# A change to a kernel

A Trainium2 kernel in raw Bass. Each change is traced through the code before it is run; then its result is given, and at the end why.

## The inputs

From the reference program:

~~~python
kernel_name = 'mk_recurrent_d1_jaxref_r4_3ddf59'
~~~

The reference program's inputs, by name, type and shape:

~~~text
L0_attn_hidden_states: float32 [4, 1024, 256]
L0_attn_attn_norm_w: float32 [256]
L0_attn_Wq: float32 [256, 1024]
L0_attn_Wk: float32 [256, 1024]
L0_attn_Wv: float32 [256, 1024]
L0_attn_Wo: float32 [1024, 256]
L0_attn_attn_out_norm_w: float32 [128]
L0_attn_mlp_norm_w: float32 [256]
L0_attn_Wgate: float32 [256, 1024]
L0_attn_Wup: float32 [256, 1024]
L0_attn_Wdown: float32 [1024, 256]
L0_ffn_w_gate: float32 [704, 256]
L0_ffn_w_up: float32 [704, 256]
L0_ffn_w_down: float32 [256, 704]
~~~

## The kernel

This version passes the check below. Parts that the changes do not touch are left out, as marked.

~~~python
from contextlib import ExitStack
import concourse.bass as bass
from concourse import mybir
ALU = mybir.AluOpType
ACT = mybir.ActivationFunctionType
AX_X = mybir.AxisListType.X
F32 = mybir.dt.float32
F32R = mybir.dt.float32r
U32 = mybir.dt.uint32
I32 = mybir.dt.int32
P = 128
BANK = 512
QUAD = 32
QUADS = P // QUAD
# ... lines 15 to 19 left out
HI, LO = 0, 1
PRODUCTS = ((HI, HI), (HI, LO), (LO, HI))
# ... lines 22 to 42 left out
def build(nc, x, attn_w, Wq, Wk, Wv, Wo, out_w, mlp_w, Wgate, Wup, Wdown, w_gate, w_up, w_down, out):
    batches, tokens, D = x.shape
    HD = Wq.shape[1]
    H = HD // P
    KD = D // P
# ... lines 48 to 50 left out
    T4 = -(-N4 // P)
    N4P = T4 * P
    HALF4 = N4 // 2
    G4 = N4 // FP4_GROUP
    CH = BANK // P
    TB = CH * P
    HALVES = tokens // TB
    BLOCKS = batches * HALVES
    STEPS = HALVES * H
    assert HALVES == 2 and H == 8 and CH == 4 and KD == 2 and FT == 2 * CH
    ROW = D + 1
    GX = D // FP4_GROUP
    WCOLS = KD * HD
    NET4 = N4 * D
    PIECE4 = NET4 // (HALVES * P)
    assert batches == 4 and PIECE4 * HALVES * P == NET4 and PIECE4 % FP4_GROUP == 0 and PIECE4 <= CH * D
    PIECE = INTER // batches
# ... lines 68 to 72 left out
    kept_xq = nc.dram_tensor("kept_xq", (BLOCKS, P, CH, D), F32).ap()
# ... lines 74 to 77 left out
    with ctx:
        def sb(name, shape, dt):
            return ctx.enter_context(nc.sbuf_tensor(name, shape, dt))
        def sem(name):
            return ctx.enter_context(nc.semaphore(name))
# ... lines 83 to 95 left out
        wdown4 = r_o[:, 0:2 * T4 * D].rearrange("p (a f n) -> p a f n", a=2, f=T4)
# ... lines 97 to 103 left out
        hqT = hid_r.cut(2, T4, P)
# ... lines 105 to 114 left out
        x_in = one.cut(CH, D)
        v_sb = one.cut(2, CH, BANK)
        xn = one.cut(2, CH, D)
        h_sb = one.cut(CH, D)
# ... lines 119 to 123 left out
        attn = one.cut(CH, P)
# ... lines 125 to 128 left out
        x2 = one.cut(CH, ROW)
# ... lines 130 to 132 left out
        v_at = CH * D
# ... lines 134 to 139 left out
        small = one.cut(12, CH)
        xq_new = one.cut(CH * D)
# ... lines 142 to 144 left out
        grid = h_sb.rearrange("p c d -> p (c d)")
        leaving = one.cut(QUADS, 2, CH * QUAD)
        arriving = r_gate4[:, 0:2 * TB].bitcast(F32).rearrange("p (a i x) -> p a i x", a=QUADS, i=2)
        gu_piece = xq_new[:, 0:2 * PIECE].rearrange("p (i n) -> p i n", i=2)
        k_perm, o_perm = (leaving[:, :, i, :].rearrange("p a (c e) -> p c a e", c=CH) for i in range(2))
        k_landed, o_landed = (arriving[:, :, i, :].rearrange("p a (c e) -> p c a e", c=CH) for i in range(2))
        o_plain = leaving[:, :, 1, :]
        assert CH == QUADS
        two = Arena(work, WORK)
        raw_gate4, raw_up4 = (two.cut(T4, D) for _ in range(2))
        xq = two.cut(CH, D)
        x2a = two.cut(CH, ROW)
        raw_down4 = [two.cut(N4P)]
        two.at = v_at + 2 * CH * BANK + CH * D
# ... lines 159 to 163 left out
        xb = two.cut(CH, D)
        res = two.cut(CH, D)
        h2 = two.cut(CH, D)
        g4 = two.cut(CH, D)
# ... lines 168 to 173 left out
        assert two.at <= 2 * T4 * D and v_at + 2 * CH * BANK + CH * D >= 2 * T4 * D + CH * (D + ROW) + N4P
        ps = ctx.enter_context(nc.psum_tensor("ps", [P, 8, BANK], F32))
# ... lines 176 to 180 left out
                    a, b = b, a
                done = pe.matmul(out_ap, a, b, start=first and n == 0, stop=last and n == 2,
                                 skip_group_check=skip)
            return done
        B_Q, B_K, B_V, B_SCORE, B_STATE, B_O, B_Y = 0, 1, 2, 3, 4, 5, 6
        B_TURN = B_V
# ... lines 187 to 192 stand in the diff
        w_parts = [(1, 0, FIRST), (0, 0, FIRST), (2, 0, BANK), (1, FIRST, HD), (0, FIRST, HD), (3, 0, D), (2, BANK, HD)]
        projections = ((Wq, wq), (Wk, wk), (Wv, wv), (Wo, wo))
        w_loaded = [sem(f"weight_part{i}_loaded") for i in range(len(w_parts))]
        w_hi, w_ready = sem("weight_hi_done"), sem("weight_ready")
        gu_loaded, gu_hi, gu_ready = sem("wgate_up_loaded"), sem("wgate_up_hi"), sem("wgate_up_ready")
# ... lines 198 to 204 stand in the diff
        q_done, q_ready = sem("q_done"), sem("q_ready")
        k_done, k_ready = sem("k_done"), sem("k_ready")
        v_done, v_ready = sem("v_done"), sem("v_ready")
        k_perm_ready, k_tok_ready = sem("k_perm_ready"), sem("k_tok_ready")
        leaving_clear, moved_out, moved_in = sem("leaving_clear"), sem("moved_out"), sem("moved_in")
        oT_ready, k_turned = sem("oT_ready"), sem("k_turned")
# ... lines 211 to 215 left out
        y_done, x2_summed, x2_sq_ready = sem("y_done"), sem("x2_summed"), sem("x2_sq_ready")
        x2_root_ready, x2_ready, x2_stored = sem("x2_root_ready"), sem("x2_ready"), sem("x2_stored")
        attn_cleared = sem("attn_cleared")
# ... lines 219 to 226 left out
        LNA, LNR = 0, 1
        OA, OR, OS, RO = 2, 3, 4, 5
        XA, XR, XS = 6, 7, 8
        HR = 9
# ... lines 231 to 234 left out
        B_GATE, B_UP, B_MLP, B_GATE4, B_UP4, B_TURN4, B_OUT4 = 0, 1, 2, 4, 5, 6, 7
# ... lines 236 to 246 left out
        h4_turned, hq_hi, hqT_ready = sem("h4_turned"), sem("hq_hi"), sem("hqT_ready")
        out4_done, g4_ready = sem("out4_done"), sem("g4_ready")
# ... lines 249 to 252 left out
        TURN_BANKS = (B_GATE4, B_UP4, B_GATE, B_UP)
        FIRST4 = min(T4, CH)
        FULL4, REST4 = N4 // P, N4 % P
        assert REST4 * 2 == P
        FIRST_TURN_BANKS = (B_TURN, B_O, B_Y, B_Y + 1)
        DOWN4_BANKS = (B_Q, B_Y)
        W4_BANKS = (B_Q, B_SCORE)
        def turned4(i, k):
            bank = (W4_BANKS if i < 2 else DOWN4_BANKS)[k]
            both = ps[:, bank:bank + 2, :].rearrange("p a b -> p (a b)")
            return both[:, 0:N4] if i < 2 else both[:, 0:N4P].rearrange("p (f n) -> p f n", n=P)
        def split4(i, part, k):
            return (wgate4, wup4)[i][:, part, k, :] if i < 2 else wdown4[:, part, :, k * P:(k + 1) * P]
        with nc.Block() as block:
            @block.sync
            def _(sp):
                sp.dma_start(x_in, x_blocks[0]).then_inc(x_loaded, 16)
                for i, (n, c0, c1) in enumerate(w_parts):
                    w = projections[n][0].rearrange("(k p) n -> p k n", p=P)
                    sp.dma_start(raw_w[n][:, :, c0:c1], w[:, :, c0:c1]).then_inc(w_loaded[i], 16)
# ... lines 273 to 277 left out
                sp.wait_ge(xn_ready, 1)
                sp.dma_start(x_in, x_blocks[1]).then_inc(x_loaded, 16)
                def exchange(value, o=None, turned_o=None, again=True):
                    if not again:
                        sp.wait_ge(leaving_clear, 1)
# ... lines 283 to 288 left out
                    if o is not None:
                        sp.wait_ge(o_norm_ready, o)
                        sp.sem_inc(passed_sp, 1)
                    sp.dma_start(moved.rearrange("b p x -> p b x"), leaving.rearrange("p b i x -> p b (i x)"))\
                      .then_inc(moved_out, 16)
                    if again:
                        sp.wait_ge(k_tok_ready, value - 1)
                        sp.sem_inc(passed_sp, 1)
                    if turned_o is not None:
# ... lines 298 to 304 left out
                def attention_transfers(b, j, first, final):
# ... lines 306 to 308 left out
                    if not (final and j >= STEPS - LAG):
                        exchange(t0 + j + 2, t0 + j if not first or j else None,
                                 t0 + j - 1 if not first or j >= LAG else None)
# ... lines 312 to 315 left out
                        sp.sem_inc(passed_sp, 1)
                        for i, w in enumerate((Wgate, Wup)):
                            sp.dma_start(gu_piece[:, i, :], w[s * P:(s + 1) * P, bass.ds(b * PIECE, PIECE)])\
                              .then_inc(gu_loaded, 16)
                    if h == 2 and not first and not final:
                        sp.wait_ge(piece_ready, n)
# ... lines 322 to 327 stand in the diff
                        sp.wait_ge(xn_ready, n + 2)
                        sp.sem_inc(passed_sp, 1)
                        sp.dma_start(x_in, x_blocks[n + 2]).then_inc(x_loaded, 16)
                    if h == 4:
                        sp.wait_ge(x2_ready, n + 1)
                        sp.sem_inc(passed_sp, 1)
                        sp.dma_start(kept[(n + BLOCKS - 1) % BLOCKS], x2).then_inc(x2_stored, 16)
# ... lines 335 to 338 left out
                    if final and j == STEPS - CH + 1:
                        sp.wait_ge(piece_stored, 16 * (BLOCKS - HALVES) + 16)
                        sp.wait_ge(o_done, b * STEPS + STEPS - CH)
                        for i, raw in enumerate((raw_gate4, raw_up4)):
                            w = quant4[i * NET4:(i + 1) * NET4].rearrange("(r d) -> r d", d=D)
                            sp.dma_start(raw[:, 0:FULL4, :], w[0:FULL4 * P].rearrange("(k p) n -> p k n", p=P))\
                              .then_inc(w4_loaded[i], 16)
                            sp.dma_start(raw[0:REST4, FULL4, :], w[FULL4 * P:N4]).then_inc(w4_loaded[i], 16)
# ... lines 347 to 354 stand in the diff
                        attention_transfers(b + 1, j, False, False)
                for j in range(ROLL, STEPS):
                    attention_transfers(batches - 1, j, False, True)
                for k in range(D // P):
                    rows = quant4[2 * NET4 + k * P * N4:2 * NET4 + (k + 1) * P * N4].rearrange("(p n) -> p n", n=N4)
                    sp.dma_start(raw_down4[k][:, 0:N4], rows).then_inc(down4_loaded, 16)
# ... lines 361 to 364 left out
                sp.wait_ge(o_done, batches * STEPS)
# ... lines 366 to 371 left out
                sp.dma_start(kept[BLOCKS - 1], x2).then_inc(x2_stored, 16)
# ... lines 373 to 380 left out
                with sp.Fori(0, BLOCKS - 1) as n:
# ... lines 382 to 395 left out
            def _(pool):
                pool.memset(ident[:, :], 0.0).then_inc(s_const, 1)
                pool.memset(causal[:, :, :], 1.0).then_inc(s_const, 1)
                pool.memset(eps[:, :], EPS).then_inc(s_const, 1)
                pool.memset(leaving[:, :, 1, :], 0.0).then_inc(leaving_clear, 1)
                pool.wait_ge(s_const, 3)
                pool.affine_select(out=ident[:, :], in_=ident[:, :], compare_op=ALU.not_equal, fill=1.0,
# ... lines 403 to 417 stand in the diff
                pool.memset(raw_up4[REST4:P, FULL4, :], 0.0).then_inc(pads_clear, 1)
                pool.wait_ge(wdown_hi, 1)
                pool.tensor_tensor(wdown[:, LO, :, :], raw_wdown, wdown[:, HI, :, :].bitcast(F32),
                                   ALU.subtract).then_inc(wdown_ready, 1)
                pool.sem_inc(product_ready, 1)
                with pool.Fori(0, BLOCKS - 1) as n:
                    pool.wait_ge(sum_read, n + 2)
                    for c in range(CH):
                        pool.wait_ge(g4_ready, n * CH + c + 2)
                        pool.sem_inc(passed_pool, 1)
                        pool.tensor_tensor(res[:, c, :], res[:, c, :], g4[:, c, :], ALU.mult).then_inc(product_ready, 1)
# ... lines 429 to 435 left out
            def _(pe):
                def turn_h(k):
                    for c in range(CH):
                        done = pe.transpose(ps[:, H_BANKS[k], c * P:(c + 1) * P], h_sb[:, c, k * P:(k + 1) * P],
                                            ident[:, :])
                    done.then_inc(h_turned, 1)
                def project(w, bank, h, parity, done_sem, first=False):
                    for k in range(KD):
                        if first:
                            pe.wait_ge(hT_ready, k + 1)
                        done = split_product(pe, ps[:, bank, :], lambda a: w[:, a, k, h * P:(h + 1) * P],
                                             lambda a: hT[:, parity, a, k, :], "weight stationary",
                                             k == 0, k == KD - 1)
                    done.then_inc(done_sem, 1)
                def values(half, c, parity, bank=B_V):
                    for k in range(KD):
                        done = split_product(pe, ps[:, bank, :], lambda a: wv[:, a, k, half * BANK:(half + 1) * BANK],
                                             lambda a: hT[:, parity, a, k, c * P:(c + 1) * P],
# ... lines 454 to 460 left out
                def out_projection(h, value):
                    pe.wait_ge(onT_ready, value)
                    for c in range(CH):
                        done = split_product(pe, ps[:, B_Y + c // 2, (c % 2) * D:(c % 2 + 1) * D],
                                             lambda a: wo[:, a, h, :], lambda a: onT[:, a, c * P:(c + 1) * P],
                                             "activation stationary", h == 0 and c % 2 == 0,
# ... lines 467 to 472 stand in the diff
                turn_h(1)
                pe.wait_ge(w_ready, 1)
                project(wk, B_K, 0, 0, k_done, first=True)
                pe.wait_ge(w_ready, 2)
                project(wq, B_Q, 0, 0, q_done)
                pe.wait_ge(w_ready, 3)
                for c in range(CH):
                    values(0, c, 0, FIRST_V_BANKS[c])
                pe.wait_ge(w_ready, len(w_parts))
# ... lines 482 to 507 left out
                def attend(b, j, first, final):
# ... lines 509 to 512 left out
                    pe.wait_ge(k_tok_ready, t0 + j + 1)
# ... lines 514 to 519 left out
                    if h == CH - 1 and ahead:
                        pe.wait_ge(h_ready, n0 + s + 2)
# ... lines 522 to 528 left out
                    for c in range(CH):
                        pe.matmul(ps[:, B_O, c * P:(c + 1) * P], attn[:, c, :], v_sb[:, half, c, hv:hv + P],
                                  start=c == 0, stop=s == 0 and c == 0, skip_group_check=True)
                    for c in range(0 if s else 1, CH):
                        before = carry[:, h, :] if c == 0 else state[:, c - 1, :]
                        if c:
                            pe.wait_ge(state_ready, b * UPDATES + updates_before(j) + c)
                        done = pe.matmul(ps[:, B_O, c * P:(c + 1) * P], qT[:, j % 2, c * P:(c + 1) * P], before,
                                         start=False, stop=True, skip_group_check=True)
                    done.then_inc(o_done, 1)
                    if not first or j >= LAG:
                        if (j - LAG) % H == 0:
                            pe.wait_ge(x2_summed, n0 + s + 1)
                        out_projection((j - LAG) % H, t0 + j - 1)
                    if final and j > PLAIN:
                        turn_o(t0 + j)
                for j in range(ROLL):
# ... lines 546 to 552 stand in the diff
                            score_and_project(b, j + 1, False)
                    for j in range(ROLL):
                        score_and_project(b + 1, j, False)
                        attend(b + 1, j, False, False)
                    score_and_project(b + 1, ROLL, False)
                for j in range(ROLL, STEPS):
                    if j > ROLL:
                        score_and_project(batches - 1, j, True)
                    attend(batches - 1, j, False, True)
# ... lines 562 to 567 left out
                def swiglu(w, bank, f, done_sem):
                    for k in range(KD):
                        done = split_product(pe, ps[:, bank, :], lambda a: w[:, a, k, f * P:(f + 1) * P],
                                             lambda a: h2T[:, a, k, :], "weight stationary", k == 0, k == KD - 1)
                    done.then_inc(done_sem, 1)
                def gate_up(n, f):
# ... lines 574 to 577 left out
                    swiglu(wgate, B_GATE, f, gate_done)
# ... lines 579 to 581 left out
                def down(n, f):
# ... lines 583 to 586 left out
                    for c in range(CH):
                        done = split_product(pe, ps[:, B_MLP + c // 2, (c % 2) * D:(c % 2 + 1) * D],
# ... lines 589 to 593 left out
                def gate_up4(n, c, halves=(0, 1)):
                    for e in halves:
                        m = 2 * c + e
                        for w, bank, read, done_sem in ((wgate4, B_GATE4, s_gate4_ready, gate4_done),
# ... lines 598 to 600 left out
                            elif w is wgate4:
                                pe.wait_ge(xT_ready, n * TURNS + KD)
                            for k in range(KD):
                                done = split_product(pe, ps[:, bank, 0:HALF4],
# ... lines 605 to 608 left out
                def turn4(n, c):
                    pe.wait_ge(h4_quantized, n * CH + c + 1)
                    for f in range(T4):
                        if f == FIRST4:
                            pe.wait_ge(g4_ready, n * CH + c + 1)
                        bank = B_TURN4 if f < FIRST4 else B_OUT4
                        done = pe.transpose(ps[:, bank, (f % CH) * P:(f % CH + 1) * P],
                                            h4[:, c % 2, f * P:(f + 1) * P], ident[:, :])
                        if f == FIRST4 - 1 or f == T4 - 1:
                            done.then_inc(h4_turned, 1)
                def down4(n, c):
                    pe.wait_ge(hqT_ready, (n * CH + c) * 2 + 2)
                    for f in range(FULL4):
                        split_product(pe, ps[:, B_OUT4, 0:D], lambda a: wdown4[:, a, f, :],
                                      lambda a: hqT[:, a, f, :], "activation stationary", f == 0, False)
                    for a in (HI, LO):
# ... lines 625 to 630 stand in the diff
                                            ident[:, :])
                    done.then_inc(w4_turned, 1)
                pe.wait_ge(w4_loaded[0], 32)
                pe.wait_ge(pads_clear, 2)
                pe.wait_ge(attn_ready, batches * STEPS)
                pe.wait_ge(state_ready, batches * UPDATES)
                for k in range(KD):
                    turn_weights4(lambda f: raw_gate4[:, f, k * P:(k + 1) * P], k, W4_BANKS[k])
                out_projection(H - 2, batches * STEPS - 1)
                turn_o(batches * STEPS)
# ... lines 641 to 644 left out
                out_projection(H - 1, batches * STEPS)
# ... lines 646 to 651 left out
                pe.wait_ge(x2_summed, BLOCKS + 1)
# ... lines 653 to 661 left out
                def networks(n, final):
                    for c in range(CH):
# ... lines 664 to 677 left out
                        if c:
                            down4(n, c - 1)
                    if not final:
                        pe.wait_ge(h2_ready, n + 2)
                        pe.wait_ge(s_gate_ready, n * FT + FT)
                        turn_activations(KD)
                        pe.wait_ge(hm_ready, n * FT + FT)
                        turn_activations(KD + 1)
                    down(n, FT - 1)
# ... lines 687 to 693 stand in the diff
            @block.scalar
            def _(act):
# ... lines 696 to 702 stand in the diff
                def turned_hi(k, parity, value):
                    act.wait_ge(h_turned, value)
                    act.activation(hT[:, parity, HI, k, :], ps[:, H_BANKS[k], :], ACT.Copy,
                                   scale=nw_attn[:, k:k + 1]).then_inc(hT_hi, 1)
                def ln_sqrt(value):
                    act.wait_ge(ln_arg_ready, value)
                    act.activation(small[:, LNR, :], small[:, LNA, :], ACT.Sqrt).then_inc(ln_root_ready, 1)
                def copy_q(value, slot):
                    act.wait_ge(q_done, value)
                    act.activation(qT[:, slot, :], ps[:, B_Q, :], ACT.Copy).then_inc(q_ready, 1)
                def copy_k(value):
                    act.wait_ge(k_done, value)
                    act.activation(kT, ps[:, B_K, :], ACT.Copy).then_inc(k_ready, 1)
                def permute_k():
                    act.activation(k_perm,
                                   ps[:, B_K, :].rearrange("p (c b t) -> p c b t", b=QUADS, t=QUAD), ACT.Copy)\
                       .then_inc(k_perm_ready, 1)
                def copy_v(value, half, c, bank=B_V):
                    act.wait_ge(v_done, value)
                    act.activation(v_sb[:, half, c, :], ps[:, bank, :], ACT.Copy).then_inc(v_ready, 1)
                def o_hi(value):
                    act.wait_ge(oT_ready, value)
                    act.activation(onT[:, HI, :], oT.rearrange("p c n -> p (c n)"), ACT.Copy).then_inc(onT_hi, 1)
                def last_o_hi(value):
                    act.wait_ge(o_turned, value)
                    act.activation(onT[:, HI, :], ps[:, B_TURN, :], ACT.Copy).then_inc(onT_hi, 1)
                def o_root(value):
                    act.wait_ge(o_done, value)
                    for c in range(CH):
                        done = act.activation(squares[:, c, :], ps[:, B_O, c * P:(c + 1) * P], ACT.Square,
                                              accum_out=small[:, OS, c:c + 1])
                    done.then_inc(o_sq_ready, 1)
                    act.wait_ge(o_sq_ready, value)
                    act.activation(small[:, OR, :], small[:, OS, :], ACT.Sqrt, scale=1.0 / P, bias=eps[:, 0:1])\
                       .then_inc(o_root_ready, 1)
                def x2_root(value):
                    act.wait_ge(x2_summed, value)
                    for c in range(CH):
                        done = act.activation(squares16[:, c, :], x2[:, c, 0:D], ACT.Square,
                                              accum_out=small[:, XS, c:c + 1])
                    done.then_inc(x2_sq_ready, 1)
                    act.wait_ge(x2_sq_ready, value)
                    act.activation(small[:, XR, :], small[:, XS, :], ACT.Sqrt, scale=1.0 / D, bias=eps[:, 0:1])\
                       .then_inc(x2_root_ready, 1)
                def weight_hi(i):
                    n, c0, c1 = w_parts[i]
                    act.wait_ge(w_loaded[i], 16)
                    scale = nw_out[:, 0:1] if n == 3 else 1.0
                    act.activation(projections[n][1][:, HI, :, c0:c1], raw_w[n][:, :, c0:c1], ACT.Copy, scale=scale)\
                       .then_inc(w_hi, 1)
                def wgate_up_hi(b, s):
                    act.wait_ge(gu_loaded, 32 * (b * HALVES + s) + 32)
                    act.sem_inc(passed_act, 1)
                    act.activation(r_gate_up[:, HI, :, s, bass.ds(b * PIECE, PIECE)], gu_piece, ACT.Copy)\
                       .then_inc(gu_hi, 1)
                act.wait_ge(s_const, 5)
                act.activation(warm[:, :], eps[:, :], ACT.Sqrt)
                ln_sqrt(1)
# ... lines 761 to 769 stand in the diff
                copy_k(1)
                permute_k()
                for i in range(4, len(w_parts)):
                    weight_hi(i)
                copy_q(1, 0)
                act.wait_ge(w_ready, 5)
                for c in range(CH):
                    copy_v(c + 1, 0, c, FIRST_V_BANKS[c])
                def attention(b, j, first, final):
# ... lines 779 to 782 left out
                    if final and last:
                        act.wait_ge(k_turned, 1)
                        act.wait_ge(ds_done, t0 + j)
                        act.activation(k_tok, chunks(ps[:, B_K, :]), ACT.Copy).then_inc(k_tok_ready, 1)
                        last_o_hi(1)
                    else:
                        copy_k(t0 + j + 2)
                        if not (final and j == STEPS - LAG):
# ... lines 791 to 793 left out
                    if (not first or j >= LAG) and not (final and last):
# ... lines 795 to 804 left out
                    if final and last:
                        last_o_hi(LAG)
                    o_root(t0 + j + 1)
                    if h < 2 and ahead:
                        ln_sqrt((n0 + s) * 2 + 2 + h + 1)
                    if h == 2 and ahead:
# ... lines 811 to 817 stand in the diff
                        attention(b + 1, j, False, False)
                for j in range(ROLL, STEPS):
                    attention(batches - 1, j, False, True)
                def activations_hi(r, value, banks=TURN_BANKS):
                    act.wait_ge(x_turned, value)
                    to, scale = (xqT, 1.0) if r < KD else (h2T, nw_mlp[:, r % KD:r % KD + 1])
                    act.activation(to[:, HI, r % KD, :], ps[:, banks[r], :], ACT.Copy, scale=scale)\
                       .then_inc(xT_hi, 1)
                def rms_normed(value):
                    act.wait_ge(xa_loaded, 16 * value)
                    for c in range(CH):
                        done = act.activation(h2[:, c, :], x2a[:, c, 0:D], ACT.Copy, scale=x2a[:, c, D:D + 1])
                    done.then_inc(h2_ready, 1)
                def silu4(n, c, halves=(0, 1)):
                    for e in halves:
                        act.wait_ge(gate4_done, n * 2 * CH + 2 * c + e + 1)
                        act.activation(s_gate4[:, e, :], ps[:, B_GATE4, 0:HALF4], ACT.Silu).then_inc(s_gate4_ready, 1)
                def mlp(n, f):
                    act.wait_ge(gate_done, n * FT + f + 1)
                    act.activation(s_gate, ps[:, B_GATE, :], ACT.Silu).then_inc(s_gate_ready, 1)
                    act.wait_ge(hm_ready, n * FT + f + 1)
                    act.activation(hmT[:, f % 2, HI, :], hm, ACT.Copy).then_inc(hm_hi, 1)
                def hq(n, c):
                    for i, (bank, f0, f1) in enumerate(((B_TURN4, 0, FIRST4), (B_OUT4, FIRST4, T4))):
                        act.wait_ge(h4_turned, (n * CH + c) * 2 + i + 1)
                        act.activation(hqT[:, HI, f0:f1, :],
                                       ps[:, bank, 0:(f1 - f0) * P].rearrange("p (f n) -> p f n", n=P), ACT.Copy)\
                           .then_inc(hq_hi, 1)
                def gate_out(n, c):
                    act.wait_ge(out4_done, n * CH + c + 1)
                    act.activation(g4[:, c, :], ps[:, B_OUT4, 0:D], ACT.Silu).then_inc(g4_ready, 1)
                def weights4_hi(i, k):
                    act.wait_ge(w4_turned, i * KD + k + 1)
                    act.activation(split4(i, HI, k), turned4(i, k), ACT.Copy).then_inc(w4_hi, 1)
                act.sem_inc(g4_ready, 1)
                for k in range(KD):
                    weights4_hi(0, k)
                last_o_hi(LAG + 1)
                for k in range(KD):
                    weights4_hi(1, k)
                activations_hi(0, 1, FIRST_TURN_BANKS)
                activations_hi(1, 2, FIRST_TURN_BANKS)
                for k in range(D // P):
# ... lines 861 to 867 left out
                act.activation(wdown[:, HI, :, :], raw_wdown, ACT.Copy).then_inc(wdown_hi, 1)
                def networks(n, final):
                    for c in range(CH):
# ... lines 871 to 881 left out
                        if c:
                            if c == 1:
                                act.wait_ge(product_ready, n * CH + 1)
                            gate_out(n, c - 1)
                    if not final:
                        for r in range(KD, TURNS):
                            activations_hi(r, (n + 1) * TURNS + r + 1)
                    hq(n, CH - 1)
                    if not final:
                        silu4(n + 1, 0)
                    gate_out(n, CH - 1)
                with act.Fori(0, BLOCKS - 1) as n:
                    networks(n, False)
                networks(BLOCKS - 1, True)
            @block.vector
            def _(dve):
                def settled(ins, mine):
                    ins.then_inc(dve1, 1)
                    dve.wait_ge(dve1, mine.next())
                def inverse_root(arg, rt, to, mine):
                    y, u = small[:, YY, :], small[:, TMP, :]
                    settled(dve.reciprocal(y, small[:, rt, :]), mine)
                    settled(dve.tensor_tensor(u, y, y, ALU.mult), mine)
                    settled(dve.scalar_tensor_tensor(u, u, -0.5, small[:, arg, :], ALU.mult, ALU.mult), mine)
                    settled(dve.scalar_tensor_tensor(to, u, 1.5, y, ALU.add, ALU.mult), mine)
                def ln_stats(parity, loaded, mine):
                    dve.wait_ge(x_loaded, loaded)
# ... lines 909 to 913 left out
                    for c in range(CH):
                        done = dve.bn_aggr(mv[:, parity, c, :], stats[:, c, :])
                    settled(done, mine)
                    dve.tensor_scalar(small[:, LNA, :], mv[:, parity, :, 1], EPS, None, ALU.add)\
                       .then_inc(ln_arg_ready, 1)
                def ln_second(parity, value, mine):
                    dve.wait_ge(ln_root_ready, value)
                    inverse_root(LNA, LNR, rstd[:, parity, :], mine)
                    u = small[:, TMP, :]
# ... lines 923 to 932 stand in the diff
                    inverse_root(LNA, LNR, small[:, HR, :], mine)
                    dve.wait_ge(xn_ready, xn_value)
                    dve.sem_inc(rr_ready, 1)
                def turned_lo(k, parity, value):
                    dve.wait_ge(hT_hi, value)
                    dve.scalar_tensor_tensor(hT[:, parity, LO, k, :], ps[:, H_BANKS[k], :], nw_attn[:, k:k + 1],
                                             hT[:, parity, HI, k, :].bitcast(F32), ALU.mult, ALU.subtract)\
                       .then_inc(hT_ready, 1)
                def o_lo(value):
                    dve.wait_ge(onT_hi, value)
                    dve.sem_inc(passed, 1)
                    dve.tensor_tensor(onT[:, LO, :], oT.rearrange("p c n -> p (c n)"), onT[:, HI, :].bitcast(F32),
                                      ALU.subtract).then_inc(onT_ready, 1)
                def last_o_lo(value):
                    dve.wait_ge(onT_hi, value)
                    dve.tensor_tensor(onT[:, LO, :], ps[:, B_TURN, :], onT[:, HI, :].bitcast(F32), ALU.subtract)\
                       .then_inc(onT_ready, 1)
                def residual(parity, value):
                    dve.wait_ge(y_done, value)
                    dve.wait_ge(x2_stored, value * 16)
                    dve.tensor_tensor(x2[:, :, 0:D], ps[:, B_Y:B_Y + 2, :].rearrange("p a (c d) -> p (a c) d", d=D),
                                      xn[:, parity, :, :], ALU.add).then_inc(x2_summed, 1)
                def x2_factor(value, mine):
                    dve.wait_ge(x2_root_ready, value)
                    settled(dve.tensor_scalar(small[:, XA, :], small[:, XS, :], 1.0 / D, EPS, ALU.mult, ALU.add), mine)
                    inverse_root(XA, XR, x2[:, :, D], mine)
                    dve.sem_inc(x2_ready, 1)
                def weight_lo(i):
                    n, c0, c1 = w_parts[i]
                    dve.wait_ge(w_hi, i + 1)
                    hi, lo = (projections[n][1][:, part, :, c0:c1] for part in (HI, LO))
                    if n == 3:
                        done = dve.scalar_tensor_tensor(lo, raw_w[n][:, :, c0:c1], nw_out[:, 0:1], hi.bitcast(F32),
                                                        ALU.mult, ALU.subtract)
                    else:
                        done = dve.tensor_tensor(lo, raw_w[n][:, :, c0:c1], hi.bitcast(F32), ALU.subtract)
                    done.then_inc(w_ready, 1)
                def wgate_up_lo(b, s):
                    dve.wait_ge(gu_hi, b * HALVES + s + 1)
                    dve.sem_inc(passed, 1)
                    hi, lo = (r_gate_up[:, part, :, s, bass.ds(b * PIECE, PIECE)] for part in (HI, LO))
# ... lines 974 to 978 left out
                def fp4_scales(data, to, scale, mine):
                    m, s_, r = (scale[:, i, :] for i in range(3))
# ... lines 981 to 989 left out
                    settled(dve.tensor_tensor(data, data, g, ALU.add), mine)
                def fp4_round(data, scale, mine):
                    settled(dve.tensor_tensor(data, data, grid[:, 0:data.shape[1]], ALU.subtract), mine)
                    return dve.tensor_tensor(groups_of(data), groups_of(data), wide(scale[:, 1, :]), ALU.mult)
                before = Tally(0)
                dve.sem_inc(xq_stored, 16)
# ... lines 996 to 1009 stand in the diff
                    dve.transpose(k_tok.rearrange("p c (a d) -> p c a d", a=QUADS), k_landed).then_inc(k_tok_ready, 1)
                def turn_o():
                    dve.transpose(oT.rearrange("p c (a d) -> p c a d", a=QUADS), o_landed).then_inc(oT_ready, 1)
                for i in range(3, len(w_parts)):
                    weight_lo(i)
                dve.wait_ge(attn_cleared, 1)
                dve.wait_ge(s_const, 5)
                def attention(b, j, first, final, mine):
# ... lines 1018 to 1023 left out
                    dve.copy_predicated(attn, causal[:, :, :].bitcast(I32).to_broadcast([P, CH, P]),
                                        ps[:, B_SCORE, :].rearrange("p (c n) -> p c n", c=CH)).then_inc(attn_ready, 1)
                    if not (final and j == STEPS - 1):
                        turn_k(t0 + j + 1)
                        if not first or j >= LAG:
# ... lines 1029 to 1037 left out
                    elif not first or j >= LAG:
# ... lines 1039 to 1041 left out
                    for c in range(updates(j)):
                        to = state[:, c, :] if c < CH - 1 else carry[:, h, :]
                        share = ps[:, B_STATE, c * P:(c + 1) * P]
                        if last is None:
# ... lines 1046 to 1065 left out
                    if h == 2 and ahead:
                        normalize(1 - s)
                        rms_factor(2 * n + 4, n + 2, mine)
# ... lines 1069 to 1071 left out
                    if h == CH:
                        dve.wait_ge(xq_stored, 16 * n + 16)
                        fp4_scales(xn[:, s, :, :].rearrange("p c d -> p (c d)"), xq_new, x_scale, mine)
# ... lines 1075 to 1086 left out
                    settled(dve.tensor_scalar(small[:, OA, :], small[:, OS, :], 1.0 / P, EPS, ALU.mult, ALU.add), mine)
                    dve.wait_ge(o_root_ready, t0 + j + 1)
                    inverse_root(OA, OR, small[:, RO, :], mine)
                    factor = small[:, RO, :]
                    if final and j >= PLAIN:
# ... lines 1092 to 1095 left out
                        dve.tensor_tensor(o_plain, ps[:, B_O, :].rearrange("p (c n) -> p c n", c=CH),
                                          factor.rearrange("p (c n) -> p c n", n=1).to_broadcast([P, CH, P]),
                                          ALU.mult).then_inc(o_norm_ready, 1)
                    else:
                        dve.wait_ge(moved_out, 16 * (t0 + j + 2))
                        dve.sem_inc(passed, 1)
                        dve.tensor_tensor(o_perm, ps[:, B_O, :].rearrange("p (c a d) -> p c a d", c=CH, a=QUADS),
                                          factor.rearrange("p (c a d) -> p c a d", a=1, d=1)
# ... lines 1104 to 1110 stand in the diff
                    for j in range(ROLL):
                        attention(b + 1, j, False, False, mine)
                    assert mine.n == DVE_LOOP, mine.n
                last_batch = Tally((batches - 1) * DVE_LOOP + before.base + before.n)
                for j in range(ROLL, STEPS):
                    attention(batches - 1, j, False, True, last_batch)
# ... lines 1117 to 1140 left out
                def activations_lo(r, value, banks=TURN_BANKS):
                    dve.wait_ge(xT_hi, value)
                    bank, k = ps[:, banks[r], :], r % KD
                    if r < KD:
                        done = dve.tensor_tensor(xqT[:, LO, k, :], bank, xqT[:, HI, k, :].bitcast(F32), ALU.subtract)
                    else:
                        done = dve.scalar_tensor_tensor(h2T[:, LO, k, :], bank, nw_mlp[:, k:k + 1],
                                                        h2T[:, HI, k, :].bitcast(F32), ALU.mult, ALU.subtract)
# ... lines 1149 to 1153 left out
                def mlp_lo(n, f):
                    dve.wait_ge(hm_hi, n * FT + f + 1)
                    dve.tensor_tensor(hmT[:, f % 2, LO, :], hm, hmT[:, f % 2, HI, :].bitcast(F32), ALU.subtract)\
# ... lines 1157 to 1163 left out
                def hq_lo(n, c):
                    for i, (bank, f0, f1) in enumerate(((B_TURN4, 0, FIRST4), (B_OUT4, FIRST4, T4))):
                        dve.wait_ge(hq_hi, (n * CH + c) * 2 + i + 1)
                        dve.tensor_tensor(hqT[:, LO, f0:f1, :],
                                          ps[:, bank, 0:(f1 - f0) * P].rearrange("p (f n) -> p f n", n=P),
                                          hqT[:, HI, f0:f1, :].bitcast(F32), ALU.subtract).then_inc(hqT_ready, 1)
                def weights4_lo(i, k):
                    dve.wait_ge(w4_hi, i * KD + k + 1)
                    hi, lo, raw = split4(i, HI, k), split4(i, LO, k), turned4(i, k)
# ... lines 1173 to 1176 left out
                    dve.tensor_tensor(lo[:, 0:FULL4, :], raw[:, 0:FULL4, :], hi[:, 0:FULL4, :].bitcast(F32), ALU.subtract)
                    dve.tensor_copy(lo[low, FULL4, :], hi[low, FULL4, :].bitcast(F32))
                    dve.tensor_scalar(lo[high, FULL4, :], ident[high, :], 0.0, None, ALU.mult)
                    dve.tensor_tensor(hi[high, FULL4, :], raw[high, FULL4, :], hi[high, FULL4, :].bitcast(F32),
# ... lines 1181 to 1185 left out
                last_o_lo(batches * STEPS)
# ... lines 1187 to 1191 left out
                for k in range(D // P):
                    weights4_lo(2, k)
                dve.wait_ge(xa_loaded, 16)
                for c in range(CH):
                    done = dve.tensor_scalar(h2[:, c, :], x2a[:, c, 0:D], x2a[:, c, D:D + 1], None, ALU.mult)
# ... lines 1197 to 1203 left out
                def networks(n, final):
                    mine = Tally(n * DVE_BLOCK)
                    for c in range(CH):
# ... lines 1207 to 1214 left out
                        if c:
                            hq_lo(n, c - 1)
# ... lines 1217 to 1223 left out
                        if c == 0:
                            product4(n, 1, 0)
                        quantize_subtract(data, mine)
                        quantize_done(c, mine)
                        if c == 0:
                            product4(n, 1, 1)
# ... lines 1230 to 1242 stand in the diff
                        dve.wait_ge(sum_read, n + 2)
                        for c in range(CH):
                            dve.wait_ge(g4_ready, n * CH + c + 2)
                            settled2(dve.tensor_tensor(res[:, c, :], res[:, c, :], g4[:, c, :], ALU.mult), mine)
                            done = dve.tensor_tensor(res[:, c, :], res[:, c, :], xb[:, c, :], ALU.add)
                            if c >= CH - 2:
                                done.then_inc(res_ready, 1)
                    assert final or mine.n == DVE_BLOCK, mine.n
                with dve.Fori(0, BLOCKS - 1) as n:
# ... lines 1252 to 1272 left out
~~~

## The check

Each version is built for the chip and then run in the instruction-level simulator with its race detector on. The run must end, and the outputs must be finite and agree with the reference within bounds. A version can fail by a data race, a semaphore race, a deadlock, NaN or inf, wrong values, a read of memory that it has not written, or a refusal by the build. The simulator fills memory that was never written with NaN and refuses most reads of bytes that still belong to an earlier tile.

## Change 1, to the kernel above

~~~diff
--- before.py
+++ after.py
@@ -187,6 +187,7 @@
         H_BANKS = (B_K, B_SCORE)
         LAG, ROLL = 2, 3
         PLAIN = STEPS - LAG - 1
+        WARM = 6
         FIRST_V_BANKS = (B_O, B_STATE, B_TURN, B_Y)
         s_nw = sem("norm_weights_loaded")
         FIRST = 2 * P
@@ -198,7 +199,7 @@
         raw4_gathered = sem("raw4_gathered")
         piece_loaded, piece_ready, piece_stored = sem("piece_loaded"), sem("piece_ready"), sem("piece_stored")
         xq_ready, xq_stored = sem("xq_ready"), sem("xq_stored")
-        x_loaded, xn_ready = sem("x_loaded"), sem("xn_ready")
+        x_loaded, xn_ready, first_xn = sem("x_loaded"), sem("xn_ready"), sem("first_xn_chunks")
         ln_arg_ready, ln_root_ready, rr_ready = sem("ln_arg_ready"), sem("ln_root_ready"), sem("rms_factor_ready")
         h_ready, h_turned = sem("h_ready"), sem("h_turned")
         hT_hi, hT_ready = sem("hT_hi"), sem("hT_ready")
@@ -322,6 +323,8 @@
                         sp.sem_inc(passed_sp, 1)
                         sp.dma_start(pieces_quant4[n - 1], w4_piece).then_inc(piece_stored, 16)
                     if h == 3 and not final:
+                        if n == 0:
+                            sp.wait_ge(raw4_gathered, 48)
                         sp.wait_ge(piece_stored, 16 * n + 16)
                         sp.sem_inc(passed_sp, 1)
                         sp.dma_start(w4_piece, pieces_raw4[n]).then_inc(piece_loaded, 16)
@@ -347,8 +350,7 @@
                 exchange(1, again=False)
                 for j in range(ROLL):
                     attention_transfers(0, j, True, False)
-                sp.wait_ge(raw4_gathered, 48)
-                with sp.Fori(0, batches - 1) as b:
+                for b in range(batches - 1):
                     for j in range(ROLL, STEPS):
                         attention_transfers(b, j, False, False)
                     for j in range(ROLL):
@@ -403,15 +405,15 @@
                                    base=0, pattern=[[-1, P]], channel_multiplier=1).then_inc(s_const, 1)
                 pool.affine_select(out=causal[:, :, :], in_=causal[:, :, :], compare_op=ALU.is_ge, fill=0.0,
                                    base=0, pattern=[[0, 1], [1, P]], channel_multiplier=-1).then_inc(s_const, 1)
-                pool.wait_ge(w_loaded[len(w_parts) - 1], 16)
+                pool.wait_ge(w_ready, len(w_parts))
+                pool.memset(attn, 0.0).then_inc(attn_cleared, 1)
+                pool.wait_ge(attn_cleared, 1)
+                pool.memset(x2, 0.0).then_inc(x2_summed, 1)
+                pool.wait_ge(k_tok_ready, LAG)
                 for i, w in enumerate((w_gate, w_up, w_down)):
                     pool.dma_start(raw4[i * NET4:(i + 1) * NET4].rearrange("(a b) -> a b", b=w.shape[1]), w)\
                         .then_inc(raw4_gathered, 16)
                 pool.sem_inc(piece_stored, 16)
-                pool.wait_ge(w_ready, len(w_parts))
-                pool.memset(attn, 0.0).then_inc(attn_cleared, 1)
-                pool.wait_ge(attn_cleared, 1)
-                pool.memset(x2, 0.0).then_inc(x2_summed, 1)
                 pool.wait_ge(o_done, batches * STEPS - CH)
                 pool.memset(raw_gate4[REST4:P, FULL4, :], 0.0).then_inc(pads_clear, 1)
                 pool.wait_ge(pads_clear, 1)
@@ -467,6 +469,9 @@
                                              h == H - 1, skip=True)
                     if h == H - 1:
                         done.then_inc(y_done, 1)
+                pe.wait_ge(leaving_clear, 1)
+                for i in range(WARM):
+                    pe.matmul(ps[:, B_O, :], leaving[:, 0, 1, :], leaving[:, :, 1, :], start=True, stop=True)
                 pe.wait_ge(s_const, 5)
                 pe.wait_ge(h_ready, 1)
                 turn_h(0)
@@ -546,7 +551,7 @@
                     score_and_project(0, j, False)
                     attend(0, j, True, False)
                 score_and_project(0, ROLL, False)
-                with pe.Fori(0, batches - 1) as b:
+                for b in range(batches - 1):
                     for j in range(ROLL, STEPS):
                         attend(b, j, False, False)
                         if j < STEPS - 1:
@@ -625,6 +630,20 @@
                         done = pe.matmul(ps[:, B_OUT4, 0:D], hqT[:, a, FULL4, :], wdown4[:, a, FULL4, :],
                                          start=False, stop=a == LO)
                     done.then_inc(out4_done, 1)
+                def last_down4(n, c):
+                    for f in range(T4):
+                        if f in (0, FIRST4):
+                            pe.wait_ge(hq_hi, (n * CH + c) * 2 + (1 if f == 0 else 2))
+                        parts = (HI, LO) if f < FULL4 else (HI,)
+                        for a in parts:
+                            pe.matmul(ps[:, B_OUT4, 0:D], hqT[:, HI, f, :], wdown4[:, a, f, :],
+                                      start=f == 0 and a == HI, stop=False)
+                    for f in range(T4):
+                        if f in (0, FIRST4):
+                            pe.wait_ge(hqT_ready, (n * CH + c) * 2 + (1 if f == 0 else 2))
+                        done = pe.matmul(ps[:, B_OUT4, 0:D], hqT[:, LO, f, :], wdown4[:, HI if f < FULL4 else LO, f, :],
+                                         start=False, stop=f == T4 - 1)
+                    done.then_inc(out4_done, 1)
                 def turn_weights4(rows_of, k, bank):
                     for f in range(T4):
                         done = pe.transpose(ps[:, bank + f // CH, (f % CH) * P:(f % CH + 1) * P], rows_of(f),
@@ -687,7 +706,9 @@
                     turn4(n, CH - 1)
                     if not final:
                         gate_up4(n + 1, 0)
-                    down4(n, CH - 1)
+                        down4(n, CH - 1)
+                    else:
+                        last_down4(n, CH - 1)
                 with pe.Fori(0, BLOCKS - 1) as n:
                     networks(n, False)
                 networks(BLOCKS - 1, True)
@@ -696,7 +717,7 @@
                 def chunks(t):
                     return t.rearrange("p (c n) -> p c n", c=CH)
                 def normed_h(parity, value):
-                    act.wait_ge(rr_ready, value)
+                    act.wait_ge(rr_ready, value - 1)
                     for c in range(CH):
                         done = act.activation(h_sb[:, c, :], xn[:, parity, c, :], ACT.Copy, scale=small[:, HR, c:c + 1])
                     done.then_inc(h_ready, 1)
@@ -761,9 +782,15 @@
                 weight_hi(0)
                 weight_hi(1)
                 ln_sqrt(2)
+                for c in range(CH):
+                    if c < CH - 1:
+                        act.wait_ge(first_xn, c + 1)
+                    else:
+                        act.wait_ge(xn_ready, 1)
+                    done = act.activation(h_sb[:, c, :], xn[:, 0, c, :], ACT.Copy, scale=small[:, HR, c:c + 1])
+                done.then_inc(h_ready, 1)
                 weight_hi(2)
                 act.wait_ge(s_nw, 48)
-                normed_h(0, 1)
                 turned_hi(0, 0, 1)
                 turned_hi(1, 0, 2)
                 weight_hi(3)
@@ -811,7 +838,7 @@
                         normed_h(1 - s, n0 + s + 2)
                 for j in range(ROLL):
                     attention(0, j, True, False)
-                with act.Fori(0, batches - 1) as b:
+                for b in range(batches - 1):
                     for j in range(ROLL, STEPS):
                         attention(b, j, False, False)
                     for j in range(ROLL):
@@ -923,10 +950,12 @@
                     settled(dve.tensor_tensor(u, rstd[:, parity, :], rstd[:, parity, :], ALU.mult), mine)
                     settled(dve.tensor_tensor(u, u, mv[:, parity, :, 1], ALU.mult), mine)
                     dve.tensor_scalar(small[:, LNA, :], u, EPS, None, ALU.add).then_inc(ln_arg_ready, 1)
-                def normalize(parity):
+                def normalize(parity, chunk_done=None):
                     for c in range(CH):
                         done = dve.tensor_scalar(xn[:, parity, c, :], x_in[:, c, :], mv[:, parity, c, 0:1],
                                                  rstd[:, parity, c:c + 1], ALU.subtract, ALU.mult)
+                        if chunk_done is not None and c < CH - 1:
+                            done.then_inc(chunk_done, 1)
                     done.then_inc(xn_ready, 1)
                 def rms_factor(value, xn_value, mine):
                     dve.wait_ge(ln_root_ready, value)
@@ -996,14 +1025,15 @@
                 ln_stats(0, 16, before)
                 dve.sem_inc(gu_ready, 1)
                 ln_second(0, 1, before)
-                normalize(0)
-                rms_factor(2, 1, before)
+                dve.wait_ge(ln_root_ready, 2)
+                inverse_root(LNA, LNR, small[:, HR, :], before)
+                normalize(0, first_xn)
                 weight_lo(0)
                 weight_lo(1)
-                weight_lo(2)
                 dve.wait_ge(s_nw, 48)
                 turned_lo(0, 0, 1)
                 turned_lo(1, 0, 2)
+                weight_lo(2)
                 def turn_k(value):
                     dve.wait_ge(moved_in, 16 * QUADS * value)
                     dve.sem_inc(passed, 1)
@@ -1104,7 +1134,7 @@
                                           .to_broadcast([P, CH, QUADS, QUAD]), ALU.mult).then_inc(o_norm_ready, 1)
                 for j in range(ROLL):
                     attention(0, j, True, False, before)
-                with dve.Fori(0, batches - 1) as b:
+                for b in range(batches - 1):
                     mine = Tally(b * DVE_LOOP + before.base + before.n)
                     for j in range(ROLL, STEPS):
                         attention(b, j, False, False, mine)
@@ -1230,13 +1260,15 @@
                     if not final:
                         for r in range(KD, TURNS):
                             activations_lo(r, (n + 1) * TURNS + r + 1)
+                    if final:
+                        hq_lo(n, CH - 1)
                     dve.wait_ge(mlp_done, n + 1)
                     dve.wait_ge(xb_loaded, 32 * n + 32)
                     dve.wait_ge(out_stored, 16 * n + 16)
                     dve.tensor_tensor(res, ps[:, B_MLP:B_MLP + 2, :].rearrange("p a (c d) -> p (a c) d", d=D),
                                       x2b[:, :, 0:D], ALU.add).then_inc(sum_read, 1)
-                    hq_lo(n, CH - 1)
                     if not final:
+                        hq_lo(n, CH - 1)
                         product4(n + 1, 0, 0)
                         product4(n + 1, 0, 1)
                     else:
~~~

### Trace

**Step 1. Hunks in order.**
1. `WARM = 6`: a constant.
2. `first_xn`: a new semaphore.
3. sync: the wait `raw4_gathered, 48` moves to `h == 3`, `n == 0`.
4. sync: `Fori` over b becomes a Python loop.
5. gpsimd: the `attn` and `x2` memsets come first, then `k_tok_ready >= 2`, then the three `raw4` DMAs and `piece_stored` +16.
6. tensor: six matmuls into `B_O` read `leaving[:, :, 1, :]`.
7. tensor: batch loop unrolled.
8. tensor: `last_down4`, on `B_OUT4`, `hqT`, `wdown4`, waiting on `hq_hi` and `hqT_ready`.
9. tensor: the final block uses it.
10. scalar: `normed_h` waits `rr_ready >= value - 1`.
11. scalar: chunked first `h_sb` write, ahead of `weight_hi(2)`.
12. scalar: batch loop unrolled.
13. vector: `normalize` may increment per chunk.
14. vector: first HR root before `normalize`, and `weight_lo(2)` later.
15. vector: batch loop unrolled.
16. vector: in the final block `hq_lo(n, CH - 1)` precedes the residual sum.

**Step 2. Moved gather wait.** Can the sync engine block forever? At j=3, b=0 (s=0, h=3, n=0), it has already run `exchange(5, ...)`, whose `wait_ge(k_tok_ready, value - 1)` needs 4. The gpsimd wait needs only `LAG` = 2, so the gathers can be issued. They raise `raw4_gathered` to 48, and `pieces_raw4[0]` is loaded only afterwards. `piece_stored` gets 16 from gpsimd, and the sync wait at n=0 needs 16. The first sync store increments it later, at h=2, n=1. The counts agree, and the order runs through sync's own wait.

**Step 3. gpsimd memsets.** `attn` and `x2` are still cleared after `w_ready >= 7`, as before. The vector engine waits `attn_cleared` before any attention step, and that increment precedes the `k_tok_ready` wait, so there is no cycle.

**Step 4. Unrolled loops.** Sync, tensor, scalar and vector now take b = 0, 1, 2 as integers. Largest x load: b=2, s=1 gives n=5, `x_blocks[7]`, with BLOCKS = 8. `pieces_quant4[n - 1]` starts at n=1. The vector tally base is `b * DVE_LOOP + before.base + before.n`. `before.n` is unchanged, since the HR root still makes four settled operations. Wait values keep their formulas.

**Step 5. Warm matmuls.** Who writes the operand? gpsimd's `memset(leaving[:, :, 1, :], 0.0).then_inc(leaving_clear, 1)`, and the tensor engine waits for 1. The shapes are 128 stationary columns and 4 x 128 = 512 moving columns, one bank. `o_perm` overwrites those bytes only after `o_done`, a later tensor completion; `k_perm` uses index i=0, other bytes. `B_O` is next written by `values(0, 0, 0, B_O)` on the same engine, and the Trainium skill's PSUM page says matmuls start and complete in program order.

**Step 6. Start-up of scalar and vector.** The HR root is settled, through `dve1`, before `normalize(0, first_xn)`. `first_xn` rises 1, 2, 3 after chunks 0, 1, 2; chunk 3 raises `xn_ready`. Scalar waits 1, 2, 3, then `xn_ready >= 1`, so every `xn` chunk and HR is ordered before its read. The first `rr_ready` increment is gone; the next `rms_factor` gives 1, and `normed_h(1 - s, n0 + s + 2)` with n0+s=0 waits for 1. Counts agree.

**Step 7. `weight_lo(2)` after the turns.** It waits `w_hi >= 3`. Scalar runs `weight_hi(2)` before `turned_hi`, and `turned_hi` needs only `h_ready`, so no cycle forms. `w_ready` still counts parts in order 0 to 6. One ordering is lost: `copy_k(1)` no longer follows the read of `raw_w[2]`. The placement of `kT` and `raw_w` is left out, so nothing is claimed there. `copy_v` still waits `w_ready >= 5`.

**Step 8. `last_down4` arithmetic.** For f < FULL4 the first pass issues HI x HI and HI x LO, and the second LO x HI: the three `PRODUCTS`. For FULL4, old `down4` used `hqT[:, a] x wdown4[:, a]` for HI and LO. The new code gives HI x HI, then LO x LO. The sum is the same, one start at f=0, one stop at f=T4-1.

**Step 9. `last_down4` and its bank.** What does `B_OUT4` hold on entry? `turn4(n, CH - 1)` comes just before it, and uses `bank = B_TURN4 if f < FIRST4 else B_OUT4`. Is the second part non-empty? `hq` waits `h4_turned` at `(n*CH+c)*2 + i + 1`, two increments per chunk. They are made at `f == FIRST4 - 1 or f == T4 - 1`, which gives two only when T4 > 4. So tiles f = 4 upward lie in `B_OUT4` from column 0: f=4 in columns 0:128, f=5, if present, in 128:256.

Numbers for n=7, c=3: (7*4+3)*2 = 62. Scalar's `hq(7, 3)` copies `B_TURN4` and raises `hq_hi` to 63. Then it waits `h4_turned >= 64` and reads `ps[:, B_OUT4, 0:(T4-4)*128]`, raising `hq_hi` to 64. Vector's `hq_lo` reads the same bank after 64 and raises `hqT_ready` to 64.

**Step 10. What the tensor engine waits for.** Old `down4` opened with `pe.wait_ge(hqT_ready, (n * CH + c) * 2 + 2)`, that is 64: both readers of `B_OUT4` were finished. New code at f=0 waits only `hq_hi >= 63`, then issues `pe.matmul(ps[:, B_OUT4, 0:D], ..., start=f == 0 and a == HI)`. That write covers columns 0:256, including the turned f=4 tile. Could the `hq_hi >= 64` wait protect it? It stands at f == FIRST4, after eight matmuls into the bank. `hqT_ready` waits come later still. Other waits between `turn4` and this call: the final branch enters `last_down4` directly, so none.

Scalar's second copy is issued right after the increment to 63, so it runs beside these matmuls, and vector's second read of `B_OUT4` is unordered with them too. The PSUM page says the chip does not arbitrate such a meeting but raises a collision, with reads returning wrong data. Even without overlap in time, the partial sum would replace the turned tile.

**Step 11. Remaining place.** Vector's early `hq_lo(n, CH - 1)` in the final block waits `hq_hi`, which depends on `turn4`; it needs nothing from the residual sum. It does not order the tensor write, which asks only for 63.

**Step 12. Weighing.** Start-up, gather and unrolled loops close, apart from the unseen placement in step 7. The fault of steps 9 and 10 is present on every schedule: no wait orders the scalar and vector reads of `B_OUT4` before the tensor engine's write. Expected forecast: the race detector reports a PSUM data race on `B_OUT4` in the last block's last chunk, before any comparison of values.

Verdict before the run: it fails with a data race (chance of passing: 4 in 100).

### Result

The version failed with a data race.

~~~text
PsumBankConflict: PSUM bank conflict (core 0): PE WRITE(ps) and the earlier Activation READ(ps) both use PSUM bank 7, partitions 0-31, and nothing orders them: the earlier instruction is Activation instruction #1119 and engine PE is only synchronized with Activation instructions through #1118.
Prior Instruction I-7830 : ACT Activation wait:S[h4_turned]>=64 out=[dt.float32r@r_v_set+2560:[[4096, 128], [1, 256]]] in=[dt.float32@ps_set+3584:[[4096, 128], [1, 256]], 0, 1, 0] func=ActivationFunctionType.Copy  update:S[hq_hi]++1
Current Instruction I-6230 :  PE Matmult wait:S[hq_hi]>=63 out=[dt.float32@ps_set+3584:[[4096, 128], [1, 256]]] in=[dt.float32r@r_o_set:[[4096, 128], [1, 256]], dt.float32r@r_v_set+2048:[[4096, 128], [1, 128]]] start_tensor_calc=True stop_tensor_calc=False tile_size=(128, 128) tile_position=(0, 0) 
~~~

## Trying a fix

Step 10 found this: bank 7 is `B_OUT4` (3584 = 7 * 512), Activation #1119 is scalar's second `hq` copy at `h4_turned` 64, and the tensor write waits only for `hq_hi` 63, which #1118 raised. The last sum needs a bank already drained.

~~~diff
--- before.py
+++ after.py
@@ -637,10 +637,10 @@
                         parts = (HI, LO) if f < FULL4 else (HI,)
                         for a in parts:
-                            pe.matmul(ps[:, B_OUT4, 0:D], hqT[:, HI, f, :], wdown4[:, a, f, :],
+                            pe.matmul(ps[:, B_GATE4, 0:D], hqT[:, HI, f, :], wdown4[:, a, f, :],
                                       start=f == 0 and a == HI, stop=False)
                     for f in range(T4):
                         if f in (0, FIRST4):
                             pe.wait_ge(hqT_ready, (n * CH + c) * 2 + (1 if f == 0 else 2))
-                        done = pe.matmul(ps[:, B_OUT4, 0:D], hqT[:, LO, f, :], wdown4[:, HI if f < FULL4 else LO, f, :],
+                        done = pe.matmul(ps[:, B_GATE4, 0:D], hqT[:, LO, f, :], wdown4[:, HI if f < FULL4 else LO, f, :],
                                          start=False, stop=f == T4 - 1)
                     done.then_inc(out4_done, 1)
@@ -871,7 +871,7 @@
                                        ps[:, bank, 0:(f1 - f0) * P].rearrange("p (f n) -> p f n", n=P), ACT.Copy)\
                            .then_inc(hq_hi, 1)
-                def gate_out(n, c):
+                def gate_out(n, c, bank=B_OUT4):
                     act.wait_ge(out4_done, n * CH + c + 1)
-                    act.activation(g4[:, c, :], ps[:, B_OUT4, 0:D], ACT.Silu).then_inc(g4_ready, 1)
+                    act.activation(g4[:, c, :], ps[:, bank, 0:D], ACT.Silu).then_inc(g4_ready, 1)
                 def weights4_hi(i, k):
                     act.wait_ge(w4_turned, i * KD + k + 1)
@@ -917,5 +917,5 @@
                     if not final:
                         silu4(n + 1, 0)
-                    gate_out(n, CH - 1)
+                    gate_out(n, CH - 1, B_GATE4 if final else B_OUT4)
                 with act.Fori(0, BLOCKS - 1) as n:
                     networks(n, False)
~~~

The last sum and its reader move to `B_GATE4`, bank 4, so both reads of bank 7 stay undisturbed. `turn4` waits for `h4_quantized` 32, which follows the product of chunk 3 and so likely scalar's last `silu4` read of bank 4; `product4` is left out. No later printed line of the final block writes that bank. Counts are unchanged. The main risk is a left-out reader or a fault hidden in the last steps. Chance of passing: 88 in 100.

The patched version passed the check.

The run confirms that the last sum and its reader in `B_GATE4` leave the turned tiles in bank 7 intact; the version was not run on a chip. The patch cures the fault and keeps both the early HI products and the split waits. That bank 4 is free rested on the left-out `product4`, as the forecast said; the passing run found no conflict there.

## Why change 1 failed

The deciding rule is in the message and in the Trainium skill's PSUM page: accesses of two engines to one bank and quadrant must be ordered by a semaphore. Before the change, `down4` opened with `hqT_ready` at (7·4+3)·2+2 = 64. Vector raises that count after its own read of the second bank, and that read waits for scalar's, so both readers had finished before the `start` matmul.

A chip would be harmed (not run): an overlap raises a collision with wrong reads, and a write that lands first destroys tiles still to be copied.

The trace in hindsight. The verdict before the run was right. Steps 9 and 10 decided it and hold. The message fixes two tiles in the bank, which step 9 left open with "f=5, if present". Step 7 is loose where it says that `turned_hi` needs only `h_ready`: it waits for `h_turned`, which the tensor engine raises after waits on `leaving_clear`, `s_const` and `h_ready`. None of these depends on `weight_lo(2)`, so there is still no cycle. Step 7 also names only one lost ordering: `permute_k()` and `copy_q(1, 0)` no longer follow the vector engine's read of `raw_w[2]` either, since `q_done` asks only for `w_ready` 2. Step 7's doubt over `kT` and `raw_w[2]` rested on left-out lines; the patched version keeps that order of `weight_lo(2)`, and the check finds no race there. The warm matmuls, the moved gathers and the unrolled loops pass with it in the simulator, though no run tested them alone. The vector read named in step 10 is not in the message; the patched version moves the write away from it too.

To carry over. When a whole-stage wait at the head of an accumulation is split into per-part waits, check whether the output bank still holds a later part's input, and list every engine that reads that bank before the first `start` matmul.
